# A change to a kernel

A Trainium2 kernel in raw Bass. Each change is traced through the code before it is run; then its result is given, and at the end why.

## The inputs

From the reference program:

~~~python
kernel_name = 'mk_sandwich_d1_jaxref_r4_a9de32'
_drawn_inputs = setup_inputs
def setup_inputs(seed: int=0):
    np.random.seed(seed)
    _w = jnp.asarray
    def _L0_attn_setup():
        import jax, jax.numpy as jnp
        import numpy as np
        B, S, D, H = (2, 512, 512, 16)
        HD = D // H
        SCALE = 1.0 / np.sqrt(D).astype(np.float32)
        key = jax.random.key(seed)
        k1, k2, k3 = jax.random.split(key, 3)
        x = jax.random.normal(k1, (B, S, D), dtype=jnp.float32)
        W_qkv = jax.random.normal(k2, (3 * D, D), dtype=jnp.float32) * (1.0 / np.sqrt(D))
        W_proj = jax.random.normal(k3, (D, D), dtype=jnp.float32) * (1.0 / np.sqrt(D))
        return {'x': x, 'W_qkv': W_qkv, 'W_proj': W_proj}
    _L0_attn_in = _L0_attn_setup()
    def _L0_ffn_setup():
        import jax, jax.numpy as jnp
        import numpy as np
        B, S, D = (2, 512, 512)
        MOE_D = 352
        E = 16
        K = 6
        ALPHA = 0.001
        def _moe_forward(x, gate_w, w_gate, w_up, w_down):
            b, s, d = x.shape
            T = b * s
            h = x.reshape(T, d)
            logits = h @ gate_w.T
            scores = jax.nn.softmax(logits.astype(jnp.float32), axis=-1)
            topk_w, topk_idx = jax.lax.top_k(scores, K)
            cw = jnp.zeros((T, E), jnp.float32)
            cw = cw.at[jnp.arange(T)[:, None], topk_idx].add(topk_w)
            y = jnp.zeros((T, d), x.dtype)
            for e in range(E):
                g = h @ w_gate[e].T
                u = h @ w_up[e].T
                out = jax.nn.silu(g) * u @ w_down[e].T
                y = y + cw[:, e:e + 1].astype(x.dtype) * out
            counts = jnp.sum(jax.nn.one_hot(topk_idx.reshape(b, s * K), E, dtype=jnp.float32), axis=1)
            ce = counts * (E / (s * K))
            scores_bse = scores.reshape(b, s, E)
            aux = jnp.mean(jnp.sum(ce * scores_bse.mean(axis=1), axis=1)) * ALPHA
            return (y.reshape(b, s, d), aux)
        key = jax.random.key(seed)
        ks = jax.random.split(key, 5)
        sd = 1.0 / np.sqrt(D)
        sm = 1.0 / np.sqrt(MOE_D)
        return {'x': jax.random.normal(ks[0], (B, S, D), jnp.float32), 'gate_w': jax.random.normal(ks[1], (E, D), jnp.float32) * sd, 'w_gate': jax.random.normal(ks[2], (E, MOE_D, D), jnp.float32) * sd, 'w_up': jax.random.normal(ks[3], (E, MOE_D, D), jnp.float32) * sd, 'w_down': jax.random.normal(ks[4], (E, D, MOE_D), jnp.float32) * sm}
    _L0_ffn_in = _L0_ffn_setup()
    _d = {'L0_attn_x': _L0_attn_in['x'], 'L0_attn_W_qkv': _L0_attn_in['W_qkv'], 'L0_attn_W_proj': _L0_attn_in['W_proj'], 'L0_ffn_gate_w': _L0_ffn_in['gate_w'], 'L0_ffn_w_gate': _L0_ffn_in['w_gate'], 'L0_ffn_w_up': _L0_ffn_in['w_up'], 'L0_ffn_w_down': _L0_ffn_in['w_down']}
    _x0 = _d['L0_attn_x']
    _d['L0_attn_x'] = jax.random.normal(jax.random.fold_in(jax.random.key(seed), 1), (1, 2048, 512), dtype=_x0.dtype)
    del _x0
    return _d
def setup_inputs(seed=0):
    import zlib
    import numpy as np
    out = dict(_drawn_inputs(seed))
    spreads = {}
    factors = {}
    for name, (base, spread) in spreads.items():
        noise = np.random.default_rng([zlib.crc32(name.encode()), seed]).standard_normal(out[name].shape)
        drawn = base * np.exp(spread * noise) if base else spread * noise
        out[name] = jnp.asarray(drawn.astype(out[name].dtype))
    for name, factor in factors.items():
        out[name] = (out[name] * factor).astype(out[name].dtype)
    return out
~~~

## The kernel

This version passes the check below. Parts that the changes do not touch are left out, as marked.

~~~python
from contextlib import ExitStack
import numpy as np
import concourse.bass as bass
# ... lines 4 to 9 stand in the diff
P = 128
T, D, H = 2048, 512, 16
HD = D // H
E, F, TOPK = 16, 352, 6
KC = D // P
NT = T // P
NB = 512
NTB = T // NB
EPS = 1e-5
SCALE = float(1.0 / np.sqrt(D))
MASKED = -1e30
LOWEST = -3e38
VW = 2 * HD + 1
PIECE = 256
# ... lines 24 to 32 left out
assert F % GROUP == 0 and E * F % (2 * P) == 0 and D == NB
def stepped(eng, first, loops, unroll, total, step):
    for t in range(first):
        step(t, t)
    with eng.Fori(0, loops) as i:
        for k in range(unroll):
            step(i * unroll + (first + k), first + k)
    for t in range(first + loops * unroll, total):
        step(t, t)
def inside(t, offset, total):
    return not isinstance(t, int) or 0 <= t + offset < total
def f32(ap):
    return ap.bitcast(F32)
def one(ap, t):
    return ap[bass.ds(t, 1)].rearrange("a p d -> (a p) d")
def three_passes(nc, out, pairs, chunks, part=None):
    for c in part or range(chunks):
        a_hi, a_lo, b_hi, b_lo = pairs(c)
# ... lines 51 to 72 stand in the diff
        spent = []
        def sem(n):
            spent.append(ctx.enter_context(nc.semaphore(n)))
            return spent[-1]
        w_raw = rows[:, 0:12, :].rearrange("p a b -> p (a b)").rearrange("p (k n) -> p k n", k=KC)
        x_in = rows[:, 12:16, :]
        xn = sb("xn", [P, 2, D], F32)
        st = sb("e_st", [P, 2, 6], F32)
        mv = sb("e_mv", [P, 2, 2], F32)
        rstd = sb("e_rstd", [P, 2, 1], F32)
        veps = sb("e_veps", [P, 1], F32)
        xt_hi, xt_lo = (multi[:, 0, i * T // 2:(i + 1) * T // 2].rearrange("p (s c q) -> p s c q", s=2, c=KC)
                        for i in range(2))
        xT_hi = sb("xT_hi", [P, KC, T], F32R)
        xT_lo = sb("xT_lo", [P, KC, T], F32R)
        w_hi = sb("e_w_hi", [P, 3, KC, PIECE], F32R)
        w_lo = sb("e_w_lo", [P, 3, KC, PIECE], F32R)
        qk_hi, qk_lo = x_in[:, 0:2, :].bitcast(F32R), x_in[:, 2:4, :].bitcast(F32R)
        tp = pb("e_tp", [P, 2, KC, P])
        vp = pb("e_vp", [P, 2, NB])
        qp = pb("e_qp", [P, 2, NB])
        ident_made, ones_set, masks_step = sem("e_ident_made"), sem("e_ones_set"), sem("e_masks_step")
# ... lines 95 to 104 left out
        block = ctx.enter_context(nc.Block())
        def slot_of(q):
            return (VPIECES + q) % 3
        def qk_units(eng, unit, before=lambda n: None):
            for q in range(QK_PIECES):
                for f in range(PIECE // P):
                    base = (q * (PIECE // P) + f) * NTB
# ... lines 112 to 120 left out
        def _(sp):
            for s in range(4):
                sp.dma_start(x_in[:, s, :], x_dram[s]).then_inc(x_landed[s], 16)
                if s < VPIECES:
                    cols = slice(2 * D + s * PIECE, 2 * D + (s + 1) * PIECE)
                    sp.dma_start(w_raw[:, :, cols], wqkv_dram[:, :, cols]).then_inc(wv_landed[s], 16)
            def tile(t, k):
                if inside(t, 4, NT):
                    sp.wait_ge(xn_ready, t + 1)
                    sp.dma_start(x_in[:, k % 4, :], one(x_dram, t + 4)).then_inc(x_landed[k % 4], 16)
# ... lines 131 to 134 left out
                if isinstance(t, int) and t == 3:
                    sp.dma_start(w_raw[:, :, 0:2 * D], wqkv_dram[:, :, 0:2 * D]).then_inc(wqk_landed, 16)
            stepped(sp, 4, 2, 4, NT, tile)
            def park(n, k, q, f, tb):
                which, row = 1 - q // 2, (q % 2) * PIECE + f * P
                sp.wait_ge(unit_lo_done, n + 1)
                for part, src in enumerate((qk_hi, qk_lo)):
                    sp.dma_start(qk_dram[2 * which + part, row:row + P, bass.ds(tb * NB, NB)],
                                 f32(src[:, k, :])).then_inc(parked[k], 16)
            def first_head(n):
                for at, stack, parts in ((PIECE_UNITS, 0, (2, 3, 2)), (3 * PIECE_UNITS, 1, (0, 0, 1))):
                    if n == at:
                        for k in range(2):
                            sp.wait_ge(parked[k], 16 * n)
                        for i, part in enumerate(parts):
                            sp.dma_start(f32(multi[i * HD:(i + 1) * HD, stack, :]), qk_dram[part, 0:HD, :]
                                         ).then_inc(head0_landed, 16)
            qk_units(sp, park, first_head)
        @block.gpsimd
        def _(pool):
            nc.gpsimd.memset(ident[:], 0.0).then_inc(ident_made, 1)
            pool.wait_ge(ident_made, 1)
            nc.gpsimd.affine_select(out=ident[:], in_=ident[:], compare_op=ALU.not_equal, fill=1.0, base=0,
                                    pattern=[[-1, P]], channel_multiplier=1).then_inc(ident_made, 1)
            nc.gpsimd.memset(ln_consts[:, 0:1], EPS).then_inc(ident_made, 1)
            nc.gpsimd.memset(ln_consts[:, 1:2], -0.5).then_inc(ident_made, 1)
            pool.wait_ge(ident_made, 4)
            nc.gpsimd.memset(f32(v_all[:, :, :, 2 * HD:VW]), 1.0).then_inc(ones_set, 1)
            def inverse_deviation(t, k):
# ... lines 164 to 166 left out
                nc.gpsimd.tensor_tensor(veps[:], mv[:, k % 2, 1:2], ln_consts[:, 0:1], ALU.add).then_inc(veps_done, 1)
                pool.wait_ge(veps_done, t + 1)
                nc.gpsimd.tensor_tensor(rstd[:, k % 2], veps[:], ln_consts[:, 1:2], ALU.pow).then_inc(rstd_done, 1)
# ... lines 170 to 178 left out
            def step(t, k):
                inverse_deviation(t, k)
                if isinstance(t, int) and t >= NT - KC:
                    if t == NT - KC:
                        pool.wait_ge(wqk_landed, 16)
                    split(0, slice(t - (NT - KC), t - (NT - KC) + 1))
            stepped(pool, 4, 2, 4, NT, step)
            for q in range(1, QK_PIECES):
                if 1 <= q <= VPIECES:
                    pool.wait_ge(v_ready, NT)
# ... lines 189 to 195 stand in the diff
                act.wait_ge(wv_landed[v], 16)
                nc.scalar.activation(w_hi[:, v], w_raw[:, :, 2 * D + v * PIECE:2 * D + (v + 1) * PIECE],
                                     ACT.Copy).then_inc(wv_hi_done, 1)
            act.wait_ge(ones_set, 1)
            def high_parts(t, k):
# ... lines 201 to 206 left out
                if inside(t, -1, NT):
                    act.wait_ge(v_ready, t)
                    nc.scalar.activation(v_all[:, :, bass.ds(t - 1, 1), 0:HD].rearrange("p h a c -> p (h a) c"),
                                         vp[:, (k - 1) % 2, :].rearrange("p (h c) -> p h c", h=H),
                                         ACT.Copy).then_inc(v_hi_done, 1)
            stepped(act, 4, 2, 4, NT + 1, high_parts)
            def unit_high(n, k, q, f, tb):
                act.wait_ge(unit_ready, n + 1)
                if not isinstance(n, int) or n >= 2:
                    act.wait_ge(parked[k], (n - k) * 16)
                nc.scalar.activation(qk_hi[:, k, :], qp[:, k, :], ACT.Copy).then_inc(unit_hi_done, 1)
            qk_units(act, unit_high)
        @block.vector
        def _(dve):
# ... lines 221 to 232 left out
            def low_parts(t, k):
# ... lines 234 to 244 left out
                if inside(t, -1, NT):
                    dve.wait_ge(v_hi_done, t)
                    v_tile = v_all[:, :, bass.ds(t - 1, 1), :].rearrange("p h a c -> p (h a) c")
                    nc.vector.tensor_tensor(v_tile[:, :, HD:2 * HD],
                                            vp[:, (k - 1) % 2, :].rearrange("p (h c) -> p h c", h=H),
                                            f32(v_tile[:, :, 0:HD]), ALU.subtract).then_inc(v_lo_done, 1)
# ... lines 251 to 266 left out
        def _(pe):
# ... lines 268 to 289 left out
            def unit(n, k, q, f, tb):
                if isinstance(n, int) and n == 0:
# ... lines 292 to 294 left out
                if not isinstance(n, int) or n >= 2:
                    pe.wait_ge(unit_lo_done, n - 1)
                cols, toks = slice(f * P, (f + 1) * P), bass.ds(tb * NB, NB)
# ... lines 298 to 302 left out
S_TILES = [(j, kp, 2 * P * max(0, kp - 2 * j)) for j in range(NTB) for kp in range(2 * j + 2)]
NS = len(S_TILES)
J_FIRST = [next(t for t, s in enumerate(S_TILES) if s[0] == j) for j in range(NTB)]
J_LAST = [max(t for t, s in enumerate(S_TILES) if s[0] == j) for j in range(NTB)]
LAG = 4
RING = 5
PIECES = [(qb, kb) for qb in range(NT) for kb in range(qb // 4 + 1)]
NPC = len(PIECES)
QA = 12
NPC_A = sum(1 for qb, _ in PIECES if qb < QA)
PIECES_AT = (0, 0, 0, 0, 0, 3, 4, 3, 4, 2, 1, 2, 1, 3, 3, 3, 3, 3, 3, 2)
PIECES_AT_A = next(t for t in range(NS) if sum(PIECES_AT[:t]) >= NPC_A)
assert sum(PIECES_AT) == NPC and NS == len(PIECES_AT) and NS % RING == 0
# ... lines 316 to 324 stand in the diff
        return range(0)
    i, left = FIRST_AT.index(t), NPC - NPC_A
    return range(NPC_A + i * left // len(FIRST_AT), NPC_A + (i + 1) * left // len(FIRST_AT))
def load_projection(sp, flat, wproj_dram, wgate_dram, landed):
    for src, at, n in ((wproj_dram, 0, KC * D), (wgate_dram, KC * D, KC * E)):
        sp.dma_start(flat[:, at:at + n].rearrange("p (k n) -> p k n", k=KC), src).then_inc(landed, 16)
def hi_dve_tiles(h):
    return HI_DVE_LAST if isinstance(h, int) and h == H - 1 else HI_DVE
def lo_pool_tiles(h):
# ... lines 334 to 340 stand in the diff
        pb = lambda n, s: ctx.enter_context(nc.psum_tensor(n, s, F32))
        sem = lambda n: ctx.enter_context(nc.semaphore(n))
        K_ROWS, ROW_MAX = 3 * HD, 3 * HD
        ks = [multi[:, 0, :], sb("k_stack1", [P, T], F32R)]
        qs = [multi[:, 1, :], sb("q_stack1", [P, T], F32R)]
        vs = [sb(f"v_head{p}", [P, NT, VW], F32R) for p in range(2)]
        prob = sb("prob", [P, RING, 2, NB], F32)
# ... lines 348 to 365 stand in the diff
        max_a_landed = [sem(f"a_max_a_landed{p}") for p in range(2)]
        max_b_landed = [sem(f"a_max_b_landed{p}") for p in range(2)]
        piece_ready, piece_done = sem("a_piece_ready"), sem("a_piece_done")
        row_max_a, row_max_b = sem("a_row_max_a"), sem("a_row_max_b")
# ... lines 370 to 379 stand in the diff
            with eng.Fori(0, (H - 2) // 2) as i:
                head(i * 2 + 1, 1, i, False, False)
                head(i * 2 + 2, 0, i + 1, False, False)
            head(H - 1, 1, (H - 1) // 2, False, True)
        def wait_hi(eng, h, t):
            tiles = hi_dve_tiles(h)
            if t in tiles:
                eng.wait_ge(hi_dve, h * len(HI_DVE) + (count_before(tiles, t) + 1))
            else:
                eng.wait_ge(hi_act, h * (NS - len(HI_DVE | WHOLE)) + (t - count_before(tiles | WHOLE, t) + 1))
        def wait_lo(eng, h, t):
            tiles = lo_pool_tiles(h)
            if t in tiles:
                eng.wait_ge(lo_pool, h * len(LO_POOL) + (count_before(tiles, t) + 1))
            else:
                eng.wait_ge(lo_dve, h * (NS - len(LO_POOL | WHOLE)) + (t - count_before(tiles | WHOLE, t) + 1))
        @block.sync
        def _(sp):
            def load_head(h, p):
                for dst, parts in ((ks[p], (2, 3, 2)), (qs[p], (0, 0, 1))):
                    for n, part in enumerate(parts):
                        sp.dma_start(f32(dst[n * HD:(n + 1) * HD, :]),
                                     qk_dram[part, bass.ds(h * HD, HD), :]).then_inc(kq_landed[p], 16)
            def load_v(h, p):
                sp.dma_start(f32(vs[p][:]), f32(v_all[:, bass.ds(h, 1), :, :]).rearrange("p a t c -> p (a t) c")
                             ).then_inc(v_landed[p], 16)
            def send_max_a(p):
                sp.dma_start(f32(qs[p][ROW_MAX:ROW_MAX + 1, 0:QA * P]).rearrange("a (t q) -> a t q", t=QA),
                             f32(max_rows[:, :])).then_inc(max_a_landed[p], 16)
            def send_max_b(p):
                sp.dma_start(f32(qs[p][ROW_MAX:ROW_MAX + 1, QA * P:T]).rearrange("a (t q) -> a t q", t=NT - QA),
# ... lines 411 to 414 left out
            for k in range(2):
                sp.wait_ge(parked[k], 16 * QK_PIECES * PIECE_UNITS)
            sp.wait_ge(max_a_out, 1)
            send_max_a(0)
            def head(h, p, visit, first, last):
                if not last:
                    if not first:
                        sp.wait_ge(scores_ready, h * NS)
                    load_head(h + 1, 1 - p)
                    if not first:
                        sp.wait_ge(pv_done, h * NS)
                    load_v(h + 1, 1 - p)
                if last:
                    sp.wait_ge(scores_ready, h * NS)
                    load_projection(sp, flat, wproj_dram, wgate_dram, wproj_landed)
                sp.wait_ge(max_b_out, h + 1)
                send_max_b(p)
                if not last:
                    sp.wait_ge(max_a_out, h + 2)
                    send_max_a(1 - p)
            heads(sp, head)
        @block.gpsimd
# ... lines 437 to 448 stand in the diff
            def head(h, p, visit, first, last):
                for t, (j, kp, c0) in enumerate(S_TILES):
                    if t in lo_pool_tiles(h):
                        pool.wait_ge(prob_ready, h * NS + (t + 1))
                        wait_hi(pool, h, t)
                        nc.gpsimd.tensor_tensor(prob_lo[:, t % RING, :, c0:NB], prob[:, t % RING, :, c0:NB],
                                                f32(prob_hi[:, t % RING, :, c0:NB]), ALU.subtract).then_inc(lo_pool, 1)
                    what = SHARED_AT.get(t)
                    if what == NTB - 1 and not first:
# ... lines 458 to 461 left out
            store_out(H - 1, H * NTB - 1, NTB - 1)
        @block.scalar
        def _(act):
            def copy_out(g, j, done):
                act.wait_ge(pv_done, done)
                if not (isinstance(g, int) and g < 2):
                    act.wait_ge(out_turned, g - 1)
                nc.scalar.activation(o_sb[:, j % 2, :], op[0:VW, :], ACT.Copy).then_inc(out_copied, 1)
            def high_part(h, t):
                if t not in hi_dve_tiles(h) | WHOLE:
                    c0 = S_TILES[t][2]
                    act.wait_ge(prob_ready, h * NS + (t + 1))
                    nc.scalar.activation(prob_hi[:, t % RING, :, c0:NB], prob[:, t % RING, :, c0:NB],
                                         ACT.Copy).then_inc(hi_act, 1)
            def head(h, p, visit, first, last):
                for t, (j, kp, c0) in enumerate(S_TILES):
                    if t == J_LAST[-1] + LAG - NS and not first:
                        copy_out(h * NTB - 1, NTB - 1, h * NS)
                    for jj in range(NTB - 1):
                        if t == J_LAST[jj] + LAG:
                            copy_out(h * NTB + jj, jj, h * NS + (J_LAST[jj] + 1))
                    act.wait_ge(scores_ready, h * NS + (t + 1))
                    if not (first and t < RING):
                        act.wait_ge(pv_done, h * NS + (t + 1 - RING))
                    nc.scalar.activation(prob[:, t % RING, :, c0:NB], sp_[:, t % 2, :, c0:NB], ACT.Exp,
                                         scale=SCALE).then_inc(prob_ready, 1)
                    high_part(h, t)
            heads(act, head)
            copy_out(H * NTB - 1, NTB - 1, H * NS)
        @block.vector
        def _(dve):
            nc.vector.memset(part_max[:], LOWEST).then_inc(maxima_cleared, 1)
            dve.wait_ge(maxima_cleared, 1)
# ... lines 495 to 502 stand in the diff
                dve.wait_ge(piece_done, h * NPC + count)
                nc.vector.tensor_reduce(row_max[:, tiles], part_max[:, tiles, :], AX_X, ALU.max).then_inc(done, 1)
            def maxima_out(h, part):
                dst, done = (max_rows, max_a_out) if part == "a" else (max_rows_b, max_b_out)
                dve.wait_ge(max_turned, h * 2 + (1 if part == "a" else 2))
                nc.vector.tensor_scalar(dst[:, :], shared[0:dst.shape[0], 0:P], -1.0, None, ALU.mult).then_inc(done, 1)
            def read_out(g):
                dve.wait_ge(out_turned, g + 1)
                turned = shared[:, 0:NTB * FW].rearrange("p (a c) -> p a c", c=FW)
# ... lines 512 to 522 stand in the diff
                    return
                c0 = S_TILES[t][2]
                wait_hi(dve, h, t)
                nc.vector.tensor_tensor(prob_lo[:, t % RING, :, c0:NB], prob[:, t % RING, :, c0:NB],
                                        f32(prob_hi[:, t % RING, :, c0:NB]), ALU.subtract).then_inc(lo_dve, 1)
            for n in range(NPC_A):
# ... lines 529 to 531 left out
            def head(h, p, visit, first, last):
                for t, (j, kp, c0) in enumerate(S_TILES):
                    if first:
                        for n in first_pieces(t):
                            piece(0, n)
                    if t == (FIRST_AT[-1] + 1 if first else 0):
                        row_maxima(h, "b")
# ... lines 539 to 544 stand in the diff
                        high_part(h, t - 1)
                    elif not first:
                        high_part(h - 1, NS - 1)
                    for n in pieces[1:3]:
                        piece(h + 1, n)
                    if t >= 1:
                        low_part(h, t - 1)
                    elif not first:
                        low_part(h - 1, NS - 1)
# ... lines 554 to 556 left out
                    if what == "max_b":
                        maxima_out(h, "b")
                    if what == "max_a" and not last:
                        maxima_out(h + 1, "a")
                    if what == NTB - 1 and not first:
                        read_out(h * NTB - 1)
# ... lines 563 to 568 stand in the diff
        @block.tensor
        def _(pe):
            def piece(h, p, n):
                qb, kb = PIECES[n]
# ... lines 573 to 585 stand in the diff
                nc.tensor.transpose(shared[0:tiles.stop - tiles.start, 0:P], row_max[:, tiles], ident[:]
                                    ).then_inc(max_turned, 1)
            def turn_out(g, j):
                pe.wait_ge(out_copied, g + 1)
                for q in range(NTB):
                    last = nc.tensor.transpose(shared[:, q * FW:q * FW + VW], o_sb[:, j % 2, q * P:(q + 1) * P],
                                               ident[0:VW, 0:VW])
                last.then_inc(out_turned, 1)
            def times_v(h, p, t, parts=(0, 1)):
                j, kp, c0 = S_TILES[t]
# ... lines 596 to 602 stand in the diff
                        last = nc.tensor.matmul(op[0:VW, cols], f32(vs[p][:, 2 * kp + b, :]), prob[:, t % RING, b, cols],
                                                start=t == J_FIRST[j] and b == 0, stop=t == J_LAST[j] and b == 1)
                    if parts[-1] == 1:
                        last.then_inc(pv_done, 1)
                    return
                for part in parts:
                    (wait_hi, wait_lo)[part](pe, h, t)
                    for b in range(2):
                        cols = slice(c0 + (P if b and kp >= 2 * j else 0), NB)
                        last = nc.tensor.matmul(op[0:VW, cols], vs[p][:, 2 * kp + b, :],
                                                (prob_hi, prob_lo)[part][:, t % RING, b, cols],
                                                start=t == J_FIRST[j] and part == b == 0,
                                                stop=t == J_LAST[j] and part == b == 1)
                if parts[-1] == 1:
                    last.then_inc(pv_done, 1)
            def scores(h, p, t):
                j, kp, c0 = S_TILES[t]
                if not (isinstance(h, int) and h == 0 and t < 2):
# ... lines 621 to 635 stand in the diff
                piece(0, 0, n)
            turn_maxima(0, "a")
            def head(h, p, visit, first, last):
                for t, (j, kp, c0) in enumerate(S_TILES):
                    if t == J_FIRST[NTB - 1]:
# ... lines 641 to 644 left out
                    if first:
                        for n in first_pieces(t):
                            piece(0, 0, n)
                    if t == 0:
                        if first:
                            pe.wait_ge(ones_set, 2)
# ... lines 651 to 654 left out
                    for part, ahead in ((0, pieces[:1]), (1, pieces[1:2])):
# ... lines 656 to 659 left out
                        elif not first:
                            times_v(h - 1, 1 - p, NS - LAG + t, (part,))
# ... lines 662 to 664 left out
                    if what == "max_b":
                        if first:
                            pe.wait_ge(max_a_out, 1)
                        else:
                            pe.wait_ge(out_read, h * NTB - 1)
# ... lines 670 to 673 left out
                    if what == 0:
                        if first:
                            pe.wait_ge(max_b_out, 1)
                        else:
                            pe.wait_ge(out_read, h * NTB)
                        turn_out(h * NTB, 0)
                    if what == 1:
                        pe.wait_ge(out_read, h * NTB + 1)
                        turn_out(h * NTB + 1, 1)
                    if what == "max_a" and not last:
                        pe.wait_ge(out_read, h * NTB + 2)
                        turn_maxima(h + 1, "a")
                    if what == 2:
                        if last:
                            pe.wait_ge(out_read, h * NTB + 2)
# ... lines 689 to 694 left out
            pe.wait_ge(out_read, H * NTB - 1)
# ... lines 696 to 706 left out
KINDS = ((4, 0, QUADS), (2, QUADS, QUADS + DOUBLES), (1, QUADS + DOUBLES, QUADS + DOUBLES + SINGLES))
# ... lines 708 to 719 left out
ENTRY = [LISTED + b if b < FORCED else
# ... lines 721 to 733 left out
KIND_AT = 32
JUST_UNDER = -(1.0 - 1e-5)
BATCHES = ((0, 4), (4, 8), (8, 11), (11, 14), (14, 16))
# ... lines 737 to 766 left out
def shared_space(ctx, nc, big, parts):
    with ExitStack() as inner:
        small = [inner.enter_context(nc.sbuf_tensor(*part)) for part in parts]
    return small, [ctx.enter_context(nc.sbuf_tensor(*one)) for one in big]
def stage_route_experts(nc, x_dram, wproj_landed, w_dram, h_dram, acc_dram, list_dram, chosen_dram, out_dram, rows, flat, ident, ln_consts):
    with ExitStack() as ctx:
        sb = lambda n, s, d: ctx.enter_context(nc.sbuf_tensor(n, s, d))
        pb = lambda n, s: ctx.enter_context(nc.psum_tensor(n, s, F32))
        sem = lambda n: ctx.enter_context(nc.semaphore(n))
# ... lines 776 to 863 left out
        block = ctx.enter_context(nc.Block())
# ... lines 865 to 872 left out
        def table_entry(table, b):
            at = next(KIND_AT * k + ENTRY[b] - lo for k, (n, lo, hi) in enumerate(KINDS) if lo <= ENTRY[b] < hi)
# ... lines 875 to 893 left out
        def _(sp):
            for s in range(4):
                sp.dma_start(x_in[:, s, :], x_dram[s]).then_inc(x_landed[s], 16)
            sp.dma_start(w_raw[0][:], w_dram[0]).then_inc(wexp_landed, 16)
            for t in range(LOGITS_IN[-1] + 3):
                if 1 <= t <= NT and t + 3 < NT:
                    sp.wait_ge(x1_ready, t)
                    sp.dma_start(x_in[:, (t + 3) % 4, :], x_dram[t + 3]).then_inc(x_landed[(t + 3) % 4], 16)
# ... lines 902 to 905 left out
                if t in ZERO_AT:
                    h = ZERO_AT.index(t)
                    sp.wait_ge(zeros_set, 1)
                    sp.dma_start(acc_dram[h].rearrange("(n p) d -> p n d", p=P),
                                 zeros[:, 0:D].unsqueeze(1).to_broadcast([P, NT + 1, D])).then_inc(cleared, 16)
# ... lines 911 to 927 left out
            def fetch_ids(b):
                col, n = sp.value_load(table_entry(column_of, b), min_val=0, max_val=NO_SLOT), max(SIZE[b], 2)
                sp.dma_start(row_ids[:, b % ID_RING, 0:n], list_dram[:, bass.ds(col, n)]).then_inc(ids_landed[b % ID_RING], 16)
# ... lines 931 to 944 left out
            sp.dma_start(chosen[:, 0:LISTED, :], chosen_dram.unsqueeze(0).to_broadcast([P, LISTED, E])).then_inc(chosen_landed, 16)
# ... lines 946 to 960 left out
            sp.dma_start(flat[:].rearrange("p (n d) -> p n d", n=8), sum_rows(1, 0, 8)).then_inc(folded[0], 16)
# ... lines 962 to 964 left out
            for t in range(NT):
                sp.wait_ge(out_ready, t + 1)
                sp.dma_start(out_dram[t], rows[:, t, :]).then_inc(out_stored, 16)
            sp.wait_ge(out_stored, 16 * NT)
        @block.gpsimd
        def _(pool):
# ... lines 971 to 974 left out
            def constants():
# ... lines 976 to 985 left out
                for kind, (size, lo, hi) in enumerate(KINDS):
                    pool.wait_ge(made, 10 + kind)
                    constant(block_rows[KIND_AT * kind:KIND_AT * (kind + 1), :], pattern=[[0, 1]], base=0,
                             channel_multiplier=size * P)
# ... lines 990 to 997 left out
                nc.gpsimd.iota(ids[:, NO_SLOT - 1:NO_SLOT + 4], pattern=[[0, 5]], base=T, channel_multiplier=1).then_inc(made, 1)
# ... lines 999 to 1001 left out
                nc.gpsimd.affine_select(out=scratch[:], in_=scratch[:], compare_op=ALU.is_ge, fill=0.0, base=-1,
                                        pattern=[[1, P]], channel_multiplier=-1).then_inc(made, 1)
                pool.wait_ge(made, CONSTANTS - 1)
                nc.gpsimd.tensor_copy(before16[:], scratch[:]).then_inc(made, 1)
            def inverse_deviation(t, which):
# ... lines 1007 to 1010 left out
                nc.gpsimd.tensor_tensor(p_veps[:, which], p_mv[:, which, j, 1:2], ln_consts[:, 0:1], ALU.add).then_inc(p_norm[which], 1)
                nc.gpsimd.tensor_scalar(p_minus[:, which], p_mv[:, which, j, 0:1], -1.0, None, ALU.mult).then_inc(p_norm[which], 1)
                pool.wait_ge(p_norm[which], 3 * t + 2)
                nc.gpsimd.tensor_tensor(p_rstd[:, which, j], p_veps[:, which], ln_consts[:, 1:2], ALU.pow).then_inc(p_norm[which], 1)
# ... lines 1015 to 1018 left out
            for t in range(NT + 1):
# ... lines 1020 to 1023 left out
                if t < NT:
                    pool.wait_ge(branch_ready, t + 1)
                    pool.wait_ge(x_landed[t % 4], 16 * (t // 4 + 1))
                    nc.gpsimd.tensor_tensor(rows[:, t, :], branch[:, t % 2, :], x_in[:, t % 4, :], ALU.add).then_inc(x1_ready, 1)
# ... lines 1028 to 1033 left out
            def gather(t):
# ... lines 1035 to 1040 left out
                nc.gpsimd.indirect_dma_start(gathered[:, t % 4, :], None, h_dram,
                                             bass.IndirectOffsetOnAxis(ap=row_id(t), axis=0)).then_inc(h_landed[t % 4], 16)
            def scatter(t):
# ... lines 1044 to 1046 left out
                nc.gpsimd.indirect_dma_start(acc_dram[sum_of(t)], bass.IndirectOffsetOnAxis(ap=row_id(t), axis=0),
                                             y_out[:, t % 4, :], None, compute_op=ALU.add).then_inc(y_added[sum_of(t)], 16)
# ... lines 1049 to 1065 left out
            for q in range(NT // 2):
# ... lines 1067 to 1071 left out
                if q < 7:
                    nc.gpsimd.dma_start(dst, sum_rows(0, lo, hi), accum_op=ALU.add).then_inc(acc_summed[q], 16)
# ... lines 1074 to 1077 left out
            for q in range(NT // 4):
# ... lines 1079 to 1081 left out
                nc.gpsimd.tensor_scalar(veps[:, four], mv[:, four, 1:2], EPS, None, ALU.add).then_inc(veps_done, 1)
# ... lines 1083 to 1086 left out
        def _(act):
# ... lines 1088 to 1103 left out
            def edges(count):
                for s, k in EDGE_ITEMS[edged[0]:edged[0] + count]:
# ... lines 1106 to 1109 left out
                    nc.scalar.activation(edge_hot[:, s % HOT_RING, k, :], edge_iota[:, window(k)], ACT.Sign,
                                         bias=codes[:, s, k:k + 1], scale=JUST_UNDER).then_inc(edge_act, 1)
                edged[0] += count
            def scaled_branch(s):
# ... lines 1114 to 1116 left out
                nc.scalar.activation(branch[:, s % 2, :], prj[:, s % 2, :], ACT.Identity, bias=p_shift[:, 0, s % 2],
                                     scale=p_rstd[:, 0, s % 2]).then_inc(branch_ready, 1)
            def scaled_rows(s):
# ... lines 1120 to 1123 left out
                nc.scalar.activation(hn[:, s % 4, :], rows[:, s, :], ACT.Identity, bias=p_shift[:, 1, s % 2],
                                     scale=p_rstd[:, 1, s % 2]).then_inc(hn_ready, 1)
# ... lines 1126 to 1175 left out
            nc.scalar.activation(half[:], list_ps[:, 0:NO_SLOT], ACT.Copy, scale=0.5).then_inc(halved, 1)
# ... lines 1177 to 1198 left out
            def weigh(t):
# ... lines 1200 to 1203 left out
                nc.scalar.activation(y_out[:, t % 4, :], yp[t % 2], ACT.Copy, scale=share[:, t % 4, 0:1]).then_inc(y_done, 1)
# ... lines 1205 to 1229 left out
        def _(dve):
# ... lines 1231 to 1259 left out
            def route_rest(b):
# ... lines 1261 to 1279 left out
                nc.vector.tensor_scalar(mask[:, tiles], rest[:, tiles, 0:E], 0.0, None, ALU.is_lt).then_inc(mask_ready, 1)
# ... lines 1281 to 1284 left out
                nc.vector.tensor_tensor(cw[:, tiles], scores[:, tiles, 0:E], mask[:, tiles], ALU.mult).then_inc(cw_ready, 1)
# ... lines 1286 to 1288 left out
                nc.vector.tensor_tensor(earlier[:, b + 1, :], earlier[:, b, :], in_batch[:], ALU.add).then_inc(earlier_ready, 1)
            def code_batch(b):
# ... lines 1291 to 1293 left out
                nc.vector.scalar_tensor_tensor(code[:, tiles], mask[:, tiles], float(CODE_BIT),
                                               rank_ps[:, 0:n * E].rearrange("p (t e) -> p t e", t=n),
                                               ALU.mult, ALU.add).then_inc(code_ready, 1)
# ... lines 1297 to 1320 left out
            def row_moments(s):
                dve.wait_ge(x1_ready, s + 1)
                nc.vector.bn_stats(p_st[:, 1, s % 2], rows[:, s, :]).then_inc(p_stats[1], 1)
# ... lines 1324 to 1370 left out
            nc.vector.scalar_tensor_tensor(ids[:, 0:NO_SLOT - 1], found[:], -1.0, empty[:, 0:NO_SLOT - 1], ALU.add, ALU.add).then_inc(ids_made, 1)
# ... lines 1372 to 1400 left out
            def low_part(t):
# ... lines 1402 to 1415 left out
                nc.vector.reduce_sum(share[:, t % 4, :], picked[:, t % 4, :], AX_X).then_inc(share_done, 1)
# ... lines 1417 to 1461 left out
            for q in range(NT // 4):
# ... lines 1463 to 1465 left out
                for t in range(4 * q, 4 * q + 4):
                    dve.wait_ge(centred, t + 1)
                    nc.vector.scalar_tensor_tensor(rows[:, t, :], final_tile(t), rstd[:, t, 0:1], rows[:, t, :],
                                                   ALU.mult, ALU.add).then_inc(out_ready, 1)
        @block.tensor
        def _(pe):
# ... lines 1472 to 1495 left out
            def router_logits(s):
# ... lines 1497 to 1500 left out
                at = (s - BATCHES[b][0]) * P
# ... lines 1502 to 1529 left out
            def list_tokens(s):
                pe.wait_ge(lane_done, TOPK * (s + 1))
                if s in EDGES_POOL:
                    pe.wait_ge(edge_pool, TOPK * (EDGES_POOL.index(s) + 1))
                else:
                    pe.wait_ge(edge_act, EDGE_ITEMS.index((s, TOPK - 1)) + 1)
# ... lines 1536 to 1637 left out
def build_layer(nc, x, wqkv, wproj, wgate, wexp, out):
    qk_dram = nc.dram_tensor("qk_parts", [4, D, T], F32, kind="Internal").ap()
# ... lines 1640 to 1645 left out
    with ExitStack() as ctx:
        rows = ctx.enter_context(nc.sbuf_tensor("rows", [P, NT, D], F32))
        ident = ctx.enter_context(nc.sbuf_tensor("ident", [P, P], F32))
        ln_consts = ctx.enter_context(nc.sbuf_tensor("ln_consts", [P, 2], F32))
        with nc.sbuf_tensor("multi", [P, 2, T], F32R) as multi:
            pass
        flat = ctx.enter_context(nc.sbuf_tensor("multi_raw", [P, 2 * T], F32))
        head0_landed = ctx.enter_context(nc.semaphore("head0_landed"))
# ... lines 1654 to 1668 stand in the diff
    import concourse.bacc as bacc
    from concourse.bass_utils import run_bass_kernel_spmd
    def contraction_first(w):
        return np.ascontiguousarray(np.asarray(w).T.reshape(KC, P, -1).transpose(1, 0, 2))
    wexp = np.zeros((E, P, WCOLS), np.float32)
# ... lines 1674 to 1676 left out
    for c, (f0, n) in enumerate(HCH):
        wexp[:, 0:n, GU + c * D:GU + (c + 1) * D] = down[:, f0:f0 + n]
    arrays = {
        "x": np.ascontiguousarray(np.asarray(L0_attn_x).reshape(T, D)),
        "wqkv": contraction_first(L0_attn_W_qkv),
        "wproj": contraction_first(L0_attn_W_proj),
        "wgate": contraction_first(L0_ffn_gate_w),
# ... lines 1684 to 1686 left out
    aps = {n: nc.dram_tensor(n, a.shape, mybir.dt.from_np(a.dtype), kind="ExternalInput").ap() for n, a in arrays.items()}
# ... lines 1688 to 1690 left out
    return r.results[0]["out"].reshape(np.asarray(L0_attn_x).shape)
~~~

## The check

Each version is built for the chip and then run in the instruction-level simulator with its race detector on. The run must end, and the outputs must be finite and agree with the reference within bounds. A version can fail by a data race, a semaphore race, a deadlock, NaN or inf, wrong values, a read of memory that it has not written, or a refusal by the build. The simulator fills memory that was never written with NaN and refuses most reads of bytes that still belong to an earlier tile.

## Change 1, to the kernel above

~~~diff
--- before.py
+++ after.py
@@ -4,6 +4,7 @@
 from concourse import mybir
 F32 = mybir.dt.float32
 F32R = mybir.dt.float32r
+BF16 = mybir.dt.bfloat16
 ALU = mybir.AluOpType
 ACT = mybir.ActivationFunctionType
 AX_X = mybir.AxisListType.X
@@ -51,22 +52,19 @@
         for n, (a, b) in enumerate(((a_hi, b_hi), (a_hi, b_lo), (a_lo, b_hi))):
             last = nc.tensor.matmul(out, a, b, start=c == n == 0, stop=c == chunks - 1 and n == 2)
     return last
-def attention_constants(nc, pool, step, ident, ident_r, mask_q, mask_k, mask_f):
+def attention_constants(nc, pool, step, past_only):
     count = [0]
     def make(ins):
         count[0] += 1
         ins.then_inc(step, 1)
         pool.wait_ge(step, count[0])
-    make(nc.gpsimd.tensor_copy(ident_r[:], ident[:]))
-    make(nc.gpsimd.memset(mask_f[:], 0.0))
-    make(nc.gpsimd.affine_select(out=mask_f[:, 0:P], in_=mask_f[:, 0:P], compare_op=ALU.is_ge, fill=MASKED,
+    make(nc.gpsimd.memset(past_only[:], 0.0))
+    make(nc.gpsimd.affine_select(out=past_only[:, NB - P:NB], in_=past_only[:, NB - P:NB], compare_op=ALU.is_ge, fill=MASKED,
                                  base=0, pattern=[[-1, P]], channel_multiplier=1))
-    make(nc.gpsimd.tensor_copy(mask_q[:], mask_f[:, 0:P]))
-    make(nc.gpsimd.memset(mask_f[:, 0:P], 0.0))
-    make(nc.gpsimd.affine_select(out=mask_f[:], in_=mask_f[:], compare_op=ALU.is_ge, fill=MASKED,
-                                 base=-P, pattern=[[1, 2 * P]], channel_multiplier=-1))
-    make(nc.gpsimd.tensor_copy(mask_k[:], mask_f[:]))
-def stage_embed_qkv(nc, x_dram, wqkv_dram, rows, v_all, ident, ln_consts, qk_dram, multi, head0_landed, parked, masks):
+def diagonals(prob, at, c0):
+    first = prob[:, at, 0, c0:c0 + P]
+    return bass.AP(first.tensor, first.offset, [first.ap[0], [NB + P, 2], [1, P]])
+def stage_embed_qkv(nc, x_dram, wqkv_dram, rows, v_all, ident, ln_consts, qk_dram, multi, head0_landed, parked, past_only):
     with ExitStack() as ctx:
         sb = lambda n, s, d: ctx.enter_context(nc.sbuf_tensor(n, s, d))
         pb = lambda n, s: ctx.enter_context(nc.psum_tensor(n, s, F32))
@@ -189,7 +187,7 @@
                 if q > VPIECES:
                     pool.wait_ge(unit_ready, (q - 2) * PIECE_UNITS)
                 split(q, slice(0, KC))
-            attention_constants(nc, pool, masks_step, ident, mask_f=xn[:, 0, 0:2 * P], **masks)
+            attention_constants(nc, pool, masks_step, past_only)
         @block.scalar
         def _(act):
             for v in range(VPIECES):
@@ -316,9 +314,12 @@
 SHARED_AT = {3: "max_b", 6: 3, 9: 0, 15: 1, 16: "max_a", 18: 2}
 KQ_LOADS = 6
 FW = VW + 1
-WHOLE = {7, 17, 18}
-HI_DVE, HI_DVE_LAST = {2, 3, 9}, {1, 2, 3, 4, 5, 8, 9, 11, 13, 15, 19}
-LO_POOL, LO_POOL_LAST = set(range(NS)) - {0, 1, 10} - WHOLE, {0, 4, 8, 10, 11, 12, 16}
+DIAGONAL = [t for t, (j, kp, _) in enumerate(S_TILES) if kp >= 2 * j]
+NARROW = {t for t in DIAGONAL if S_TILES[t][2]}
+WIDE = set(DIAGONAL) - NARROW
+WHOLE = NARROW | {17}
+HI_DVE, HI_DVE_LAST = WIDE, WIDE | {2, 6, 8, 13, 15}
+LO_POOL, LO_POOL_LAST = set(range(NS)) - {0} - WHOLE, {3, 7, 9, 12, 14, 16}
 FIRST_AT = (0, 1, 2)
 def first_pieces(t):
     if t not in FIRST_AT:
@@ -334,7 +335,7 @@
     return LO_POOL_LAST if isinstance(h, int) and h == H - 1 else LO_POOL
 def count_before(which, t):
     return sum(1 for s in which if s < t)
-def stage_attention(nc, rows, v_all, ident, qk_dram, multi, head0_landed, parked, masks, flat, wproj_dram, wgate_dram,
+def stage_attention(nc, rows, v_all, ident, qk_dram, multi, head0_landed, parked, past_only, flat, wproj_dram, wgate_dram,
                     wproj_landed, spent):
     with ExitStack() as ctx:
         sb = lambda n, s, d: ctx.enter_context(nc.sbuf_tensor(n, s, d))
@@ -348,18 +349,20 @@
         prob_hi = sb("prob_hi", [P, RING, 2, NB], F32R)
         prob_lo = sb("prob_lo", [P, RING, 2, NB], F32R)
         o_sb = sb("o_sb", [VW, 2, NB], F32)
-        ident_r, mask_q, mask_k = (masks[n] for n in ("ident_r", "mask_q", "mask_k"))
+        keep = sb("keep", [P, P], F32)
+        piece_seen = sb("piece_seen", [P, 2], F32)
+        masked_max = sb("masked_max", [P, NB - P + NB], BF16)
         part_max = sb("part_max", [P, NT, NTB], F32)
         row_max = sb("row_max", [P, NT], F32)
         max_rows = sb("max_rows", [QA, P], F32R)
         max_rows_b = sb("max_rows_b", [NT - QA, P], F32R)
-        o_turned = sb("o_turned", [P, NTB, 2 * HD], F32)
         recip = sb("recip", [P, NTB, 1], F32)
         o_sum = sb("o_sum", [P, NTB, HD], F32)
         mp = pb("a_mp", [P, 2, NB])
         sp_ = pb("a_sp", [P, 2, 2, NB])
         op = pb("a_op", [P, NB])
         shared = pb("a_shared", [P, NB])
+        keep_made = sem("a_keep_made")
         ones_set, maxima_cleared = sem("a_ones_set"), sem("a_maxima_cleared")
         kq_landed = [head0_landed, sem("a_kq_landed1")]
         v_landed = [sem(f"a_v_landed{p}") for p in range(2)]
@@ -370,10 +373,11 @@
         max_a_out, max_b_out = sem("a_max_a_out"), sem("a_max_b_out")
         scores_ready, prob_ready = sem("a_scores_ready"), sem("a_prob_ready")
         hi_act, hi_dve = sem("a_hi_act"), sem("a_hi_dve")
+        masked = sem("a_masked")
         lo_dve, lo_pool = sem("a_lo_dve"), sem("a_lo_pool")
         pv_done, out_copied = sem("a_pv_done"), sem("a_out_copied")
         max_turned, out_turned, out_stored = sem("a_max_turned"), sem("a_out_turned"), sem("a_out_stored")
-        out_read, out_summed, recip_done = sem("a_out_read"), sem("a_out_summed"), sem("a_recip_done")
+        out_read, recip_done = sem("a_out_read"), sem("a_recip_done")
         block = ctx.enter_context(nc.Block())
         def heads(eng, head):
             head(0, 0, 0, True, False)
@@ -437,12 +441,14 @@
         def _(pool):
             for p in range(2):
                 nc.gpsimd.memset(f32(ks[p][ROW_MAX:ROW_MAX + 1, :]), 1.0).then_inc(ones_set, 1)
+            pool.wait_ge(ones_set, 2)
+            nc.gpsimd.memset(keep[:], -LOWEST).then_inc(keep_made, 1)
+            pool.wait_ge(keep_made, 1)
+            nc.gpsimd.affine_select(out=keep[:], in_=keep[:], compare_op=ALU.is_ge, fill=0.0,
+                                    base=0, pattern=[[1, P]], channel_multiplier=-1).then_inc(keep_made, 1)
             def store_out(h, g, j):
+                pool.wait_ge(recip_done, g + 1)
                 pool.wait_ge(out_read, g + 1)
-                nc.gpsimd.tensor_tensor(o_sum[:], o_turned[:, :, 0:HD], o_turned[:, :, HD:2 * HD], ALU.add
-                                        ).then_inc(out_summed, 1)
-                pool.wait_ge(out_summed, g + 1)
-                pool.wait_ge(recip_done, g + 1)
                 nc.gpsimd.tensor_tensor(rows[:, NTB * j:NTB * (j + 1), bass.ds(h * HD, HD)], o_sum[:],
                                         recip[:].to_broadcast([P, NTB, HD]), ALU.mult
                                         ).then_inc(out_stored, 1)
@@ -495,8 +501,18 @@
             def piece(h, n):
                 qb, kb = PIECES[n]
                 width = min(NB, (qb + 1) * P - kb * NB)
+                if kb < qb // 4:
+                    dve.wait_ge(piece_ready, h * NPC + (n + 1))
+                    nc.vector.reduce_max(part_max[:, qb, kb:kb + 1], mp[:, n % 2, 0:width], AX_X).then_inc(piece_done, 1)
+                    return
+                if not (isinstance(h, int) and h == 0 and qb < 2):
+                    dve.wait_ge(piece_done, h * NPC + (PIECES.index((qb - 2, (qb - 2) // 4)) + 1 if qb >= 2 else
+                                                       PIECES.index((NT - 2 + qb, NTB - 1)) + 1 - NPC))
                 dve.wait_ge(piece_ready, h * NPC + (n + 1))
-                nc.vector.reduce_max(part_max[:, qb, kb:kb + 1], mp[:, n % 2, 0:width], AX_X).then_inc(piece_done, 1)
+                nc.vector.memset(piece_seen[:, qb % 2:qb % 2 + 1], 0.0)
+                nc.vector.tensor_tensor_reduce(out=masked_max[:, (NB - P) * (qb % 2):(NB - P) * (qb % 2) + width], in0=mp[:, n % 2, 0:width],
+                                               in1=past_only[:, NB - width:NB], scale=1.0, scalar=LOWEST, op0=ALU.add, op1=ALU.max,
+                                               accum_out=part_max[:, qb, kb:kb + 1]).then_inc(piece_done, 1)
             def row_maxima(h, part):
                 tiles, count, done = ((slice(0, QA), NPC_A, row_max_a) if part == "a" else
                                       (slice(QA, NT), NPC, row_max_b))
@@ -512,11 +528,21 @@
                 if not (isinstance(g, int) and g == 0):
                     dve.wait_ge(out_stored, g)
                 nc.vector.reciprocal(recip[:], turned[:, :, 2 * HD:VW]).then_inc(recip_done, 1)
-                nc.vector.tensor_copy(o_turned[:], turned[:, :, 0:2 * HD]).then_inc(out_read, 1)
+                nc.vector.tensor_reduce(o_sum[:], turned[:, :, 0:2 * HD].rearrange("p a (s c) -> p a c s", s=2), AX_X, ALU.add
+                                        ).then_inc(out_read, 1)
+            def mask(h, t):
+                if t in DIAGONAL:
+                    dve.wait_ge(keep_made, 2)
+                    dve.wait_ge(prob_ready, h * NS + (t + 1))
+                    block = diagonals(prob, t % RING, S_TILES[t][2])
+                    nc.vector.tensor_tensor(block, block, keep[:].rearrange("p (a q) -> p a q", a=1).to_broadcast([P, 2, P]),
+                                            ALU.min).then_inc(masked, 1)
             def high_part(h, t):
                 if t in hi_dve_tiles(h):
                     c0 = S_TILES[t][2]
                     dve.wait_ge(prob_ready, h * NS + (t + 1))
+                    if t in DIAGONAL:
+                        dve.wait_ge(masked, h * len(DIAGONAL) + (DIAGONAL.index(t) + 1))
                     nc.vector.tensor_copy(prob_hi[:, t % RING, :, c0:NB], prob[:, t % RING, :, c0:NB]).then_inc(hi_dve, 1)
             def low_part(h, t):
                 if t in lo_pool_tiles(h) | WHOLE:
@@ -539,6 +565,10 @@
                     if t == PIECES_AT_A and not last:
                         row_maxima(h + 1, "a")
                     pieces = [] if last else list(range(sum(PIECES_AT[:t]), sum(PIECES_AT[:t + 1])))
+                    if t >= 1:
+                        mask(h, t - 1)
+                    elif not first:
+                        mask(h - 1, NS - 1)
                     for n in pieces[:1]:
                         piece(h + 1, n)
                     if t >= 1:
@@ -563,6 +593,7 @@
                     if what in range(NTB - 1):
                         read_out(h * NTB + what)
             heads(dve, head)
+            mask(H - 1, NS - 1)
             high_part(H - 1, NS - 1)
             low_part(H - 1, NS - 1)
             read_out(H * NTB - 1)
@@ -573,13 +604,8 @@
                 k0, k1 = kb * NB, min((kb + 1) * NB, (qb + 1) * P)
                 if not (isinstance(h, int) and h == 0 and n < 2):
                     pe.wait_ge(piece_done, h * NPC + (n - 1))
-                diagonal = k1 == (qb + 1) * P
-                last = nc.tensor.matmul(mp[:, n % 2, 0:k1 - k0], qs[p][0:K_ROWS, qb * P:(qb + 1) * P],
-                                        ks[p][0:K_ROWS, k0:k1], start=True, stop=not diagonal)
-                if diagonal:
-                    last = nc.tensor.matmul(mp[:, n % 2, k1 - k0 - P:k1 - k0], ident_r[:], mask_q[:],
-                                            start=False, stop=True)
-                last.then_inc(piece_ready, 1)
+                nc.tensor.matmul(mp[:, n % 2, 0:k1 - k0], qs[p][0:K_ROWS, qb * P:(qb + 1) * P],
+                                 ks[p][0:K_ROWS, k0:k1], start=True, stop=True).then_inc(piece_ready, 1)
             def turn_maxima(h, part):
                 tiles, done = (slice(0, QA), row_max_a) if part == "a" else (slice(QA, NT), row_max_b)
                 pe.wait_ge(done, h + 1)
@@ -596,7 +622,9 @@
                 if parts[0] == 0 and t == J_FIRST[j] and not (isinstance(h, int) and h == 0 and j == 0):
                     pe.wait_ge(out_copied, h * NTB + j)
                 if t in WHOLE:
-                    if parts[0] == 0:
+                    if parts[0] == 0 and t in NARROW:
+                        pe.wait_ge(masked, h * len(DIAGONAL) + (DIAGONAL.index(t) + 1))
+                    elif parts[0] == 0:
                         pe.wait_ge(prob_ready, h * NS + (t + 1))
                     for b in parts:
                         cols = slice(c0 + (P if b and kp >= 2 * j else 0), NB)
@@ -621,15 +649,10 @@
                     pe.wait_ge(prob_ready, h * NS + (t - 1))
                 for b in range(2):
                     kb = 2 * kp + b
-                    diagonal = kp >= 2 * j
-                    skipped = P if diagonal and b and not (isinstance(h, int) and h == 0) else 0
+                    skipped = P if kp >= 2 * j and b and not (isinstance(h, int) and h == 0) else 0
                     first = c0 + skipped
                     last = nc.tensor.matmul(sp_[:, t % 2, b, first:NB], ks[p][0:ROW_MAX + 1, kb * P:(kb + 1) * P],
-                                            qs[p][0:ROW_MAX + 1, j * NB + first:(j + 1) * NB], start=True, stop=not diagonal)
-                    if diagonal:
-                        mask = mask_k[:, :] if b and not skipped else mask_k[:, P:2 * P]
-                        last = nc.tensor.matmul(sp_[:, t % 2, b, first:first + mask.shape[1]], ident_r[:], mask,
-                                                start=False, stop=True)
+                                            qs[p][0:ROW_MAX + 1, j * NB + first:(j + 1) * NB], start=True, stop=True)
                 last.then_inc(scores_ready, 1)
             pe.wait_ge(kq_landed[0], 16 * KQ_LOADS)
             for n in range(NPC_A):
@@ -1654,15 +1677,11 @@
         wproj_landed = ctx.enter_context(nc.semaphore("wproj_landed"))
         with ExitStack() as early:
             v_all = early.enter_context(nc.sbuf_tensor("v_all", [P, H, NT, VW], F32R))
-            masks = {n: early.enter_context(nc.sbuf_tensor(n, shape, dtype)) for n, shape, dtype in (
-                ("ident_r", [P, P], F32R),
-                ("mask_q", [P, P], F32R),
-                ("mask_k", [P, 2 * P], F32R),
-                )}
+            past_only = early.enter_context(nc.sbuf_tensor("past_only", [P, NB], F32))
             parked = [early.enter_context(nc.semaphore(f"qk_parked{i}")) for i in range(2)]
             spent = stage_embed_qkv(nc, x_tiles, wqkv, rows, v_all, ident, ln_consts, qk_dram, multi, head0_landed, parked,
-                                    masks)
-            stage_attention(nc, rows, v_all, ident, qk_dram, multi, head0_landed, parked, masks, flat, wproj, wgate,
+                                    past_only)
+            stage_attention(nc, rows, v_all, ident, qk_dram, multi, head0_landed, parked, past_only, flat, wproj, wgate,
                             wproj_landed, spent)
         stage_route_experts(nc, x_tiles, wproj_landed, wexp, h_dram, acc_dram, list_dram, chosen_dram, out_tiles, rows, flat, ident, ln_consts)
 def kernel(L0_attn_x, L0_attn_W_qkv, L0_attn_W_proj, L0_ffn_gate_w, L0_ffn_w_gate, L0_ffn_w_up, L0_ffn_w_down):
~~~

### Trace

1. Hunks in order.
 - A `BF16` name.
 - `attention_constants` now fills only `past_only` [P,512], in three Pool steps on `masks_step`. `diagonals` builds a two-block view of `prob`.
 - Tile sets `DIAGONAL`, `NARROW`, `WIDE`, `WHOLE`, `HI_DVE*` and `LO_POOL*` change.
 - SBUF gains `keep`, `piece_seen` and `masked_max`, and loses `o_turned`. Semaphores `keep_made` and `masked` arrive, and `out_summed` goes.
 - Pool builds `keep`; `store_out` reads `o_sum` directly.
 - Vector `piece` masks diagonal pieces by `tensor_tensor_reduce`. `read_out` reduces into `o_sum`. `mask` edits `prob`. `high_part` waits on `masked`.
 - PE drops its mask matmuls in `piece` and `scores`. `times_v` waits on `masked` for narrow tiles.
 - `build_layer` swaps three mask tensors for `past_only`.

2. Tile sets by hand. j=0 gives t=0,1; j=1 gives 2..5; j=2 gives 6..11; j=3 gives 12..19. `DIAGONAL` = [0,1,4,5,10,11,18,19], `NARROW` = {1,5,11,19}, `WIDE` = {0,4,10,18}, `WHOLE` = {1,5,11,17,19}. `HI_DVE` has 4 tiles, and ACT takes 20-9=11 per head. `LO_POOL` has 14, leaving one tile (t=0) for `lo_dve`, and 20-19=1 matches. The last-head sets do not intersect `WHOLE`. Earlier heads contribute `h * len(HI_DVE)`, so the counts for h=15 start at 60 and 165. Every counter agrees with its increments.

3. Is the masked view right? `diagonals` starts at b=0, column c0, and steps `NB + P` = 640 elements, which is b=1, column c0+128. For c0=256 the last block is b=1 columns 384..511, inside the slot. The partition step is `first.ap[0]` and later dims stay in the row, as the Trainium skill's SBUF page requires. `keep` is 3e38 where q-p >= 0 and 0 elsewhere; partitions of `prob` are keys and columns are queries, so `min` zeroes the future and leaves the past. 3e38 is finite in fp32.

4. What of b=1, columns c0..c0+127, which `mask` never touches? In head 0 `skipped` is 0, so they hold computed future scores. In later heads they hold older finite PSUM values. `times_v` begins b=1 at c0+P on diagonal tiles, so they are read only by copies and subtractions. Without the -1e30 mask, could the exponential overflow? Scores are dots over 32 roughly unit values, times 1/22.6, so the exponent is of order one.

5. Who orders `prob`? Exp increments `prob_ready`, and `mask` waits for `h * NS + (t + 1)`. It increments `masked`, in `DIAGONAL` order, 8 per head. For t=4, h=0 `high_part` waits `masked` >= 3, which is tiles 0,1,4. Pool and Vector low parts wait on `hi_dve`, which follows the mask. For t=5 PE waits `masked` >= 4 and reads `prob` as fp32. For t=17 it waits on `prob_ready`, and that tile has no mask. ACT copies only tiles outside `HI_DVE | WHOLE`, so it reads no diagonal tile. The next exp in the slot waits `pv_done` for t-5. The last tile, 19 of head 15, gets its mask after `heads(dve, head)`. No unordered pair appears.

6. Does the earlier mask wait form a cycle? At Vector iteration 5, `mask(4)` comes before the pieces of iteration 5. Exp 4 needs scores 4, and PE work before that can need pieces only up to iteration 4, already done on Vector. Exp 4 also needs `pv_done` for earlier tiles, whose masks and parts ran at earlier iterations. The PE order lines around 645..664 are partly left out; the printed lag of 4 for `times_v` leaves room. At iteration 19 Pool's low part of tile 18 waits for Vector's high part there, while `read_out` at 18 needs only the store of t=15. No loop closes.

7. Accumulation groups in `op`: starts occur at t=0,2,6,12 with part=b=0, none in `WHOLE`. Stops at t=1,5,11,19 are now in the `WHOLE` branch, with b=1 stop true. Columns 0:512 are covered by the start matmul with c0=0 each time, and later ones add.

8. Diagonal pieces. Width is (qb%4+1)*128, and `past_only[:, NB - width:NB]` ends with the triangle p-k >= 0, so the triangle sits on the last 128 keys. One input is in PSUM, the other in SBUF. The max seed is `LOWEST`. `masked_max` even qb uses 0..383 (widths 128, 384); odd uses 384..895 (256, 512). They are disjoint and within 896. The bf16 product is never read; `part_max` stays fp32.

9. Reuse of those halves and of the unread `piece_seen`: qb=2 waits for piece 0 done, value 1 in head 0. qb=0 of head h waits for `index((14,3))+1-40` = -4, so h*40-4, and qb=1 for h*40. All these increments come from Vector in order. `row_maxima` still counts 24 and 40, since each piece increments once. PE reuses a `mp` bank after piece n-2, as before.

10. `read_out`: the view "p a (s c) -> p a c s" sums column c with c+32, the two V halves, into [P,4,32], all fp32. `dve.wait_ge(out_stored, g)` precedes it, so Pool has finished the previous `o_sum` and `recip`. Pool waits both `recip_done` and `out_read` before multiplying. PE rewrites `shared` after `out_read`, the later of the two Vector reads.

11. Constants. `past_only` is made on Pool with a wait between steps in the embed block, before the attention block. `keep` is memset, waited on, selected, and Vector waits 2. Old names `ident_r`, `mask_q`, `mask_k` have no printed reader left.

12. Space in bytes per partition: `rows` 32768, `ident` 512, `ln_consts` 8, `multi_raw` 16384, `v_all` 66560, `past_only` 2048 give 118280. Stacks 16384, `vs` 8320, three `prob` rings 61440, `o_sb` 4096 give 208520. `keep` 512, `piece_seen` 8, `masked_max` 1792, `part_max` 256, `row_max` 64, max rows 1024, `recip` 16, `o_sum` 512 give 212704. The Trainium skill puts usable space near 208 KiB, 212992. Padding the small tensors to 32 bytes adds 64 and it still fits, by a small margin.

13. Weighing: no certain fault was found. The tightest point is the space sum, which closes by a small margin. The riskiest new access is the in-place `min` on `prob`, closed by `dve.wait_ge(masked, ...)` before the high part and `pe.wait_ge(masked, ...)` before the narrow matmuls. The residual doubt is builder treatment of `tensor_tensor_reduce` with a bf16 output. The version is expected to pass.

Verdict before the run: it passes the check (chance of passing: 82 in 100).

### Result

The version passed the check. It also gave the right result on a Trainium2 chip.

## Why change 1 passed

A near version failed with a data race:

~~~text
RaceCondition: Serialization hazard (Pool instruction with Q7 core 0 writing SBUF partitions 96-111 then Pool instruction with Q7 core 6 writing SBUF partitions 96-111): the earlier instruction is Pool instruction #60 and engine Pool is only synchronized with Pool instructions through #58 when the current instruction issues; two Q7 cores both reading, or both writing, the same 16 SBUF partitions at the same time can corrupt data and hang the Pool engine (seen on trn2 hardware). Make the Pool engine wait for the earlier instruction's completion before it issues the current one.
Earlier instruction:
[cut]
~~~

From that version to this one:

~~~diff
--- before.py
+++ after.py
@@ -351,5 +351,5 @@
         o_sb = sb("o_sb", [VW, 2, NB], F32)
         keep = sb("keep", [P, P], F32)
-        piece_seen = sb("piece_seen", [P, 1], F32)
+        piece_seen = sb("piece_seen", [P, 2], F32)
         masked_max = sb("masked_max", [P, NB - P + NB], BF16)
         part_max = sb("part_max", [P, NT, NTB], F32)
@@ -442,4 +442,5 @@
             for p in range(2):
                 nc.gpsimd.memset(f32(ks[p][ROW_MAX:ROW_MAX + 1, :]), 1.0).then_inc(ones_set, 1)
+            pool.wait_ge(ones_set, 2)
             nc.gpsimd.memset(keep[:], -LOWEST).then_inc(keep_made, 1)
             pool.wait_ge(keep_made, 1)
@@ -509,5 +510,5 @@
                                                        PIECES.index((NT - 2 + qb, NTB - 1)) + 1 - NPC))
                 dve.wait_ge(piece_ready, h * NPC + (n + 1))
-                nc.vector.memset(piece_seen[:], 0.0)
+                nc.vector.memset(piece_seen[:, qb % 2:qb % 2 + 1], 0.0)
                 nc.vector.tensor_tensor_reduce(out=masked_max[:, (NB - P) * (qb % 2):(NB - P) * (qb % 2) + width], in0=mp[:, n % 2, 0:width],
                                                in1=past_only[:, NB - width:NB], scale=1.0, scalar=LOWEST, op0=ALU.add, op1=ALU.max,
~~~

The easiest place to break was the new Pool work at the start of the attention block. `nc.gpsimd.memset(f32(ks[p][ROW_MAX:ROW_MAX + 1, :]), 1.0)` starts at partition 96, since `ROW_MAX` is 3 * `HD` = 96. Cores are counted from the start partition, so core 0 serves it. The added `nc.gpsimd.memset(keep[:], -LOWEST)` starts at 0, so core 6 serves partitions 96-111. Pool issue order does not hold one core behind another.

`pool.wait_ge(ones_set, 2)` makes both ones-row memsets complete first. The near version lacked it. Its message names core 0 writing 96-111 and then core 6 writing 96-111, with Pool synchronized only through #58. Instruction #60 is likely the second ones-row memset, and the later one likely the `keep` memset; the cut message does not print them.

The rule on two cores writing the same partitions comes from the message. The Trainium skill's GPSIMD page supports the basis, that consecutive Pool instructions are no barrier between cores. In the kernel before the change, the next Pool compute was a low part behind `prob_ready`, and thus behind the PE's `pe.wait_ge(ones_set, 2)` before the first scores.

The new `masked` and `keep_made` waits order the in-place `min`. The `piece_seen` edits are not tied to this message.

The trace in hindsight. The pass was reached without the deciding point: step 11 covers `keep` with "memset, waited on, selected" and never sets it against the ones-row memsets or quotes `pool.wait_ge(ones_set, 2)`.

Step 1 is false: it says `past_only` is filled "in three Pool steps". The new `attention_constants` has two `make` calls, a memset and an `affine_select`.

The other counts hold, among them the sum of 212704 bytes, under about 212,800, and 14 Pool low tiles leaving one for `lo_dve`.

Step 6 leaned on left-out PE lines, and step 4 on an estimate of score size. The result settles both for this input, along with the doubt over `tensor_tensor_reduce` with a bf16 output.

To carry over. When a change adds a full-height Pool instruction after one that starts at another partition, work out which Q7 core serves each 16-partition group in both, and find a wait that covers the earlier one's completion, or an explicit drain, wherever different cores both read or both write a group.
